# A change to a kernel

A Trainium2 kernel in raw Bass for eight cores. Each change is traced through the code before it is run; then its result is given, and at the end why.

## The inputs

From the reference program:

~~~python
kernel_name = 'mk_xattn_ffn_d1_seqx_r8_41d876'
~~~

The reference program's inputs, by name, type and shape, before any split over the cores:

~~~text
x: float32 [4, 256, 256]
ctx_1024: float32 [4, 256, 128]
L0_xattn_in_proj_w: float32 [256, 128]
L0_xattn_conv_w: float32 [256, 4]
L0_xattn_conv_b: float32 [256]
L0_xattn_x_proj_w: float32 [40, 256]
L0_xattn_dt_proj_w: float32 [256, 8]
L0_xattn_dt_proj_b: float32 [256]
L0_xattn_A_log: float32 [256, 16]
L0_xattn_D: float32 [256]
L0_ffn_wg: float32 [8, 256]
L0_ffn_gate_w: float32 [8, 256, 512]
L0_ffn_up_w: float32 [8, 256, 512]
L0_ffn_down_w: float32 [8, 512, 256]
L0_ffn_shared_gate_w: float32 [256, 512]
L0_ffn_shared_up_w: float32 [256, 512]
L0_ffn_shared_down_w: float32 [512, 256]
~~~

## The kernel

This version passes the check below. Parts that the changes do not touch are left out, as marked.

~~~python
from contextlib import ExitStack
import concourse.bass as bass
from concourse import mybir
F32 = mybir.dt.float32
F32R = mybir.dt.float32r
BF16 = mybir.dt.bfloat16
ALU = mybir.AluOpType
ACT = mybir.ActivationFunctionType
AX_X = mybir.AxisListType.X
P = 128
CORES = 8
B = 4
L = 256
OWN = 128
WIN = 2 * OWN
DM = 128
H = 256
KH = H // P
NS = 16
DR = 8
DC = 4
I = 512
IC = I // P
E = 8
EPS = 1e-5
BC = 2 * NS
R_HIGH, R_DT, R_MID, R_LOW = range(0, P, 2 * NS)
SHARED = E
NG = 4
GROUPS = NS // NG
UNITS = [(k, g) for k in range(KH) for g in range(GROUPS)]
BLOCKS = WIN // P
KINDS = 3
GATE, UP, DOWN = range(KINDS)
TAP_ORDER = [(0, 1), (0, 2), (1, 1), (0, 3), (1, 2), (1, 3)]
MAT = KH * I
EXPERTS = [SHARED] + list(range(E))
STEPS = len(EXPERTS)
RAW = 8
SPLIT = 11
BEFORE = 9
ROUND_AHEAD = 1
SPLIT_AHEAD = 1
assert IC * H == MAT and WIN == L and BLOCKS == 2
def use_order():
    order = []
    for i in range(STEPS + 2):
        if i < STEPS:
            order += [(i, GATE), (i, UP)]
        if i >= 2:
            order.append((i - 2, DOWN))
    return order
ORDER = use_order()
MATS = len(ORDER)
PLACE = {m: n for n, m in enumerate(ORDER)}
ON_VECTOR = {15, 19, 23}
C_CTX = 0
C_INW = C_CTX + DC - 1 + WIN
C_TAPS = C_INW + H
C_CONVB = C_TAPS + KH * DC
C_FIRST = C_CONVB + KH
C_XPW = C_FIRST
C_IDENT = C_XPW + KH * (P + NS)
C_SEL = C_IDENT + P
C_LIVE = C_SEL + NS
C_ALOG = C_LIVE + 1
C_D = C_ALOG + KH * NS
C_RANK = C_D + KH
C_WG = C_RANK + E
C_END = C_WG + KH * E
def build(nc, xz, xo, params, dt_w, weights, out):
    with ExitStack() as stack:
        def sb(name, shape, dt=F32):
            return stack.enter_context(nc.sbuf_tensor(name, shape, dt))
        def sem(name):
            return stack.enter_context(nc.semaphore(name))
        par = sb("par", [P, C_END])
        dtw = sb("dtw", [DR + 1, H])
        xz_sb = sb("xz_sb", [P, KH, H])
        xo_sb = sb("xo_sb", [P, H])
# ... lines 81 to 88 left out
        ident = par[:, C_IDENT:C_SEL]
# ... lines 90 to 101 left out
        conv = sb("conv", [P, KH, WIN])
        tanh_u = sb("tanh_u", [P, KH, WIN])
        u2 = sb("u2", [P, KH, WIN])
# ... lines 105 to 113 left out
        du_t = sb("du_t", [P, KH, BLOCKS, P])
        decay = [sb(f"decay{i}", [P, NG, WIN]) for i in range(2)]
        state = [sb(f"state{i}", [P, NG, WIN]) for i in range(2)]
        part = [sb(f"part{i}", [P, NG, OWN]) for i in range(2)]
        stats = sb("stats", [P, 2 * KH, 6])
        mv = sb("mv", [P, KH + 1, 2])
        neg_half_v = sb("neg_half_v", [P, KH + 1])
        lnv = sb("lnv", [P, KH + 1])
        rstd = sb("rstd", [P, KH + 1])
        nr = sb("nr", [P, KH + 1])
        root = sb("root", [P, KH + 1])
        half_root = sb("half_root", [P, KH])
        shift = sb("shift", [P, KH])
        neg_mean = sb("neg_mean", [P, KH])
        z = sb("z", [P, KH, OWN])
        gate2 = sb("gate2", [P, KH, OWN])
        gate_t = sb("gate_t", [P, H])
        xo_sum = sb("xo_sum", [P, 1])
# ... lines 132 to 143 left out
        both = sb("both", [P, E])
        wts = sb("wts", [P, E + 1])
        def flat(buf, i):
            return buf[:, :, :].rearrange("p n t -> p (n t)")[:, i * I:(i + 1) * I]
# ... lines 148 to 153 left out
        ps_drive = [stack.enter_context(nc.psum_tensor(f"drives{i}", [P, 2 * I], F32)) for i in range(2)]
        bank = [ps_drive[i // 2][:, i % 2 * I:(i % 2 + 1) * I] for i in range(4)]
        bank += [stack.enter_context(nc.psum_tensor(f"bank{i}", [P, I], F32))[:, :] for i in range(4, 8)]
        ps_conv = bank[0:2]
        ps_xdbl = bank[0]
        ps_ut = bank[1].rearrange("p (k b c) -> p k b c", k=KH, b=BLOCKS)
        ps_tanh_z = bank[2][:, 0:H].rearrange("p (k t) -> p k t", k=KH)
        ps_filler = bank[3]
        ps_step = [bank[4 + k][:, 0:BLOCKS * P].rearrange("p (b c) -> p b c", b=BLOCKS) for k in range(KH)]
        ps_c = bank[4]
        ps_gt = bank[5][:, H:]
        ps_y = [bank[5], bank[6]]
        ps_bt = bank[7][:, 0:BLOCKS * NS]
        ps_delta = bank[6:8]
        ps_filler_late = bank[1]
        ps_xct = bank[2:4]
        ps_logits = bank[3][:, 0:E]
        ps_shifted = bank[3][:, 32:32 + E]
# ... lines 172 to 179 left out
        xz_in, xo_in = sem("xz_in"), sem("xo_in")
        w_in = [sem(f"w_in{i}") for i in range(RAW)]
        out_stored = sem("out_stored")
        filler_set, eps_set, ones_set, zeros_set = sem("filler_set"), sem("eps_set"), sem("ones_set"), sem("zeros_set")
# ... lines 184 to 187 left out
        taps_done = [sem(f"taps_done{k}") for k in range(KH)]
        tanh_u_done, u_done = sem("tanh_u_done"), sem("u_done")
        xdbl_done, bt_done, ut_done = sem("xdbl_done"), sem("bt_done"), sem("ut_done")
        dt_rows_done, rows_hi_done, row_rest_done, rows_done = sem("dt_rows_done"), sem("rows_hi_done"), sem("row_rest_done"), sem("rows_done")
        b_t_done, diag_b_done = sem("b_t_done"), sem("diag_b_done")
        dtp_done, abs_done, exp_done, step_w_done, ln_done = sem("dtp_done"), sem("abs_done"), sem("exp_done"), sem("step_w_done"), sem("ln_done")
        q_done, t_done, delta_done, du_done, turned_done = sem("q_done"), sem("t_done"), sem("delta_done"), sem("du_done"), sem("turned_done")
        decay_done, drive_done, scan_done, c_done = sem("decay_done"), sem("drive_done"), sem("scan_done"), sem("c_done")
        part_done, y_done = sem("part_done"), sem("y_done")
        zstats_link, zmv_done, zn_link, z_done = sem("zstats_link"), sem("zmv_done"), sem("zn_link"), sem("z_done")
        vneg_done, shift_done, tanh_z_done, gate2_done = sem("vneg_done"), sem("shift_done"), sem("tanh_z_done"), sem("gate2_done")
        root_done, lnv_done, rstd_done = sem("root_done"), sem("lnv_done"), sem("rstd_done")
        gt_done, gate_t_done = sem("gt_done"), sem("gate_t_done")
        xo_sum_done, gated_y_done, sum0_done, mean_done = sem("xo_sum_done"), sem("gated_y_done"), sem("sum0_done"), sem("mean_done")
# ... lines 202 to 211 left out
        def lo_ready(n):
            if n in ON_VECTOR:
                return lo_vector, sum(m in ON_VECTOR for m in range(n + 1))
            return lo_pool, sum(m not in ON_VECTOR for m in range(n + 1))
        block = stack.enter_context(nc.Block())
        @block.sync
        def _(sp):
            sp.dma_start(par[:, 0:C_FIRST], params[:, 0:C_FIRST]).then_inc(par_in, 16)
            sp.dma_start(par[:, C_FIRST:], params[:, C_FIRST:]).then_inc(par2_in, 16)
            sp.dma_start(dtw[:, :], dt_w).then_inc(dtw_in, 16)
            sp.dma_start(xo_sb[:, :], xo).then_inc(xo_in, 16)
            for n, (i, m) in enumerate(ORDER):
                if n >= RAW:
                    sp.wait_ge(*lo_ready(n - RAW))
                sp.dma_start(w_raw[n % RAW][:, :], weights[EXPERTS[i], m]).then_inc(w_in[n % RAW], 16)
            sp.wait_ge(result_done, 1)
            sp.dma_start(out, result[:, :]).then_inc(out_stored, 16)
            sp.wait_ge(out_stored, 16)
        @block.tensor
        def _(pe):
            def keep_warm(count, bank_of=ps_filler, cols=I):
                for _ in range(count):
                    nc.tensor.matmul(bank_of[:, 0:cols], filler[:, 0:P], filler[:, 0:cols], start=True, stop=True)
# ... lines 235 to 242 left out
                keep_warm(2, cols=3 * P)
            def turn_u(k):
                for b in range(BLOCKS):
                    mm = nc.tensor.transpose(ps_ut[:, k, b, :], u2[:, k, b * P:(b + 1) * P], ident)
                mm.then_inc(ut_done, 1)
            pe.wait_ge(par2_in, 16)
            for k in range(KH):
                pe.wait_ge(u_done, k + 1)
                mm = nc.tensor.matmul(ps_xdbl[:, 0:WIN], xp_w[:, k, 0:P], u2[:, k, :], start=(k == 0), stop=(k == KH - 1))
                if k == 0:
                    turn_u(0)
            mm.then_inc(xdbl_done, 1)
            for b in range(BLOCKS):
                for k in range(KH):
                    mm = nc.tensor.matmul(ps_bt[:, b * NS:(b + 1) * NS], u2[:, k, b * P:(b + 1) * P], xp_w[:, k, P:P + NS],
                                          start=(b == 0 and k == 0), stop=(k == KH - 1), skip_group_check=True)
            mm.then_inc(bt_done, 1)
            pe.wait_ge(dt_rows_done, 1)
            pe.wait_ge(dtw_in, 16)
            for k in range(KH):
                for b in range(BLOCKS):
                    mm = nc.tensor.matmul(ps_step[k][:, b, :], dt_rows[:, b * P:(b + 1) * P], dtw[:, k * P:(k + 1) * P],
                                          start=(b == 0), stop=True, skip_group_check=True)
                mm.then_inc(dtp_done, 1)
            turn_u(1)
            def turn_delta(k):
                pe.wait_ge(delta_done, k + 1)
                for b in range(BLOCKS):
                    mm = nc.tensor.transpose(ps_delta[k][:, b * P:(b + 1) * P], delta_t[:, k, b, :], ident)
                mm.then_inc(turned_done, 1)
            def drives(u):
                k, g = UNITS[u]
                pe.wait_ge(diag_b_done, g + 1)
                pe.wait_ge(du_done, k + 1)
                if u >= 2:
                    pe.wait_ge(scan_done, u - 1)
                some = NG // 2
                for half in range(2):
                    to = ps_drive[1 - u % 2][:, half * I:(half + 1) * I].rearrange("p (n b t) -> p n b t", n=some, b=BLOCKS)
                    first = g * NG + half * some
                    for b in range(BLOCKS):
                        mm = nc.tensor.matmul(to[:, :, b, :], du_t[:, k, b, :], diag_b[:, b, first:first + some, :],
                                              start=(b == 0), stop=True, skip_group_check=True)
                mm.then_inc(drive_done, 1)
            def spread_c(u):
                k, g = UNITS[u]
                if u >= 1:
                    pe.wait_ge(part_done, u)
                for n in range(NG):
                    c = g * NG + n
                    mm = nc.tensor.matmul(ps_c[:, n * OWN:(n + 1) * OWN], sel[:, c:c + 1].to_broadcast([P, P]),
                                          rows[:, :], start=(n == 0), stop=True, skip_group_check=True)
                mm.then_inc(c_done, 1)
            def skip(k):
                nc.tensor.matmul(ps_y[k][:, 0:P], u2[:, k, OWN:], diag_d[:, k, :], start=True, stop=False,
                                 skip_group_check=True)
            def add_states(u):
                k, g = UNITS[u]
                pe.wait_ge(part_done, u + 1)
                for n in range(NG):
                    mm = nc.tensor.matmul(ps_y[k][:, 0:P], part[u % 2][:, n, :], ident, start=False,
                                          stop=(g == GROUPS - 1 and n == NG - 1), is_transpose=True, skip_group_check=True)
                mm.then_inc(y_done, 1)
            turn_delta(0)
            pe.wait_ge(rows_done, 1)
            pe.wait_ge(sel_done, 1)
            spread_c(0)
            pe.wait_ge(gate2_done, 1)
            drives(0)
            pe.wait_ge(b_t_done, 1)
            turn_delta(1)
            for k in range(KH):
                mm = nc.tensor.transpose(ps_gt[:, k * P:(k + 1) * P], gate2[:, k, :], ident)
            mm.then_inc(gt_done, 1)
            pe.wait_ge(du_done, KH)
            drives(1)
            pe.wait_ge(diag_d_done, 1)
            pe.wait_ge(gate_t_done, 1)
            skip(0)
            for u in range(len(UNITS)):
                if u + 2 < len(UNITS):
                    drives(u + 2)
                if u == GROUPS:
                    pe.wait_ge(decay_done, GROUPS)
                    skip(1)
                add_states(u)
                if u + 1 < len(UNITS):
                    spread_c(u + 1)
            pe.wait_ge(gated_y_done, KH)
            keep_warm(3, ps_filler_late)
            for k in range(KH):
                pe.wait_ge(xc_done, k + 1)
                nc.tensor.transpose(ps_xct[k][:, 0:P], xc[:, k * P:(k + 1) * P], ident).then_inc(xct_done, 1)
            def logits():
                pe.wait_ge(xc_t_done, KH)
                for k in range(KH):
                    mm = nc.tensor.matmul(ps_logits, xc_t[:, k, :], wg[:, k, :], start=(k == 0), stop=(k == KH - 1))
                mm.then_inc(logits_done, 1)
            def project(i, m):
                n = PLACE[i, m]
# ... lines 343 to 359 left out
            def turn(i):
                pe.wait_ge(hid_done, i + 1)
                if i >= 2:
                    pe.wait_ge(hid_lo_done, i - 1)
                else:
                    pe.wait_ge(xc_t_done, KH)
                for c in range(IC):
                    mm = nc.tensor.transpose(ps_hid[i % 2][:, c * P:(c + 1) * P], hid[i % 2][:, c * P:(c + 1) * P], ident)
                mm.then_inc(hidt_done, 1)
            def down(i):
                n = PLACE[i, DOWN]
                s = n % SPLIT
                pe.wait_ge(w_hi_done, n + 1)
                pe.wait_ge(hid_hi_done, i + 1)
                low_terms = [(hid_hi, w_lo), (hid_lo, w_hi)]
                todo = [(hid_hi, w_hi)] + (low_terms if i else low_terms[::-1])
                for a, (h, w) in enumerate(todo):
                    if w is w_lo:
                        pe.wait_ge(*lo_ready(n))
                    if h is hid_lo:
                        pe.wait_ge(hid_lo_done, i + 1)
                    for c in range(IC):
                        mm = nc.tensor.matmul(ps_out, h[i % 2][:, c, :], w[s][:, c * H:(c + 1) * H],
                                              start=(i == 0 and a == 0 and c == 0),
                                              stop=(i == STEPS - 1 and a == len(todo) - 1 and c == IC - 1),
                                              skip_group_check=True)
                mm.then_inc(mat_used, 1)
# ... lines 387 to 395 left out
                    down(i - 2)
        @block.scalar
        def _(act):
            act.dma_start(xz_sb[:, :, :], xz.rearrange("(k p) h -> p k h", p=P)).then_inc(xz_in, 16)
            def split_hi(n):
                act.wait_ge(w_in[n % RAW], 16 * (n // RAW + 1))
                if n >= SPLIT:
                    act.wait_ge(mat_used, n - SPLIT + 1)
                nc.scalar.copy(w_hi[n % SPLIT][:, :], w_raw[n % RAW][:, :]).then_inc(w_hi_done, 1)
            def variance_log(at):
                nc.scalar.activation(lnv[:, at], mv[:, at, 1], ACT.Ln, bias=eps[:, :]).then_inc(lnv_done, 1)
            def inverse_root(at, count):
                act.wait_ge(lnv_done, count)
                nc.scalar.activation(rstd[:, at], lnv[:, at], ACT.Exp, scale=-0.5).then_inc(rstd_done, 1)
            def tables(name):
                act.preload_act_table_set(name)
            tables("natural_log_exp_and_others")
            act.wait_ge(par_in, 16)
            for k in range(KH):
                act.wait_ge(xin_done, k + 1)
                nc.scalar.activation(conv[:, k, :], ps_conv[k][:, 0:WIN], ACT.Identity, bias=conv_b[:, k:k + 1],
                                     scale=taps[:, k, 0:1]).then_inc(tap0_done, 1)
            act.wait_ge(eps_set, 1)
            act.wait_ge(zmv_done, 1)
            variance_log(slice(0, KH))
            act.wait_ge(par2_in, 16)
            nc.scalar.activation(a_neg[:, :], a_log, ACT.Exp).then_inc(a_exp_done, 1)
            inverse_root(slice(0, KH), 1)
            tables("exp_and_others")
            for k in range(KH):
                act.wait_ge(taps_done[k], DC - 1)
                nc.scalar.activation(tanh_u[:, k, :], conv[:, k, :], ACT.Tanh, scale=0.5).then_inc(tanh_u_done, 1)
            act.wait_ge(shift_done, 1)
            act.wait_ge(xz_in, 16)
            for k in range(KH):
                nc.scalar.activation(ps_tanh_z[:, k, :], xz_sb[:, k, 0:OWN], ACT.Tanh, bias=shift[:, k:k + 1],
                                     scale=half_root[:, k:k + 1]).then_inc(tanh_z_done, 1)
            tables("natural_log_exp_and_others")
            act.wait_ge(dt_rows_done, 1)
            nc.scalar.mul(rows[:, :], ps_xdbl[:, OWN:WIN], 0.5).then_inc(rows_hi_done, 1)
            act.wait_ge(bt_done, 1)
            act.wait_ge(live_done, 1)
            nc.scalar.mul(b_t[:, 0, :], ps_bt[:, 0:NS], live_half[:, :])
            nc.scalar.mul(b_t[:, 1, :], ps_bt[:, NS:], 0.5).then_inc(b_t_done, 1)
            def step_size(k):
                act.wait_ge(dtp_done, k + 1)
                nc.scalar.activation(step_abs[:, k, :, :], ps_step[k], ACT.Abs).then_inc(abs_done, 1)
            def step_exp(k):
                act.wait_ge(abs_done, k + 1)
                nc.scalar.activation(step_e[:, k, :, :], step_abs[:, k, :, :], ACT.Exp, scale=-1.0).then_inc(exp_done, 1)
            def step_1e(k):
                act.wait_ge(exp_done, k + 1)
                nc.scalar.activation(step_w[:, k, :, :], step_e[:, k, :, :], ACT.Identity, bias=1.0).then_inc(step_w_done, 1)
            def step_log(k):
                act.wait_ge(exp_done, k + 1)
                nc.scalar.activation(step_ln[:, k, :, :], step_e[:, k, :, :], ACT.Ln, bias=1.0).then_inc(ln_done, 1)
            step_size(0)
            step_exp(0)
# ... lines 454 to 456 left out
            step_exp(1)
            step_1e(1)
            step_log(1)
            def decays(u):
                k, g = UNITS[u]
                if u >= 2:
                    act.wait_ge(scan_done, u - 1)
                for n in range(NG):
                    c = k * NS + g * NG + n
                    ins = nc.scalar.activation(decay[u % 2][:, n, 1:], ps_delta[k][:, 1:WIN], ACT.Exp, scale=a_neg[:, c:c + 1])
                ins.then_inc(decay_done, 1)
            act.wait_ge(zeros_set, 1)
            act.wait_ge(a_neg_done, 1)
            split = 0
            for u, (k, g) in enumerate(UNITS):
                act.wait_ge(turned_done, k + 1)
                decays(u)
                if u == 0:
                    act.wait_ge(gt_done, 1)
                    nc.scalar.mul(gate_t[:, :], ps_gt, 0.5).then_inc(gate_t_done, 1)
                else:
                    split_hi(split)
                    split += 1
            while split < BEFORE:
                split_hi(split)
                split += 1
# ... lines 483 to 511 left out
        def _(pool):
            nc.gpsimd.memset(filler[:, :], 1.0).then_inc(filler_set, 1)
            nc.gpsimd.memset(eps[:, :], EPS).then_inc(eps_set, 1)
            nc.gpsimd.memset(dt_rows[:, :], 1.0).then_inc(ones_set, 1)
            nc.gpsimd.memset(decay[0][:, :, 0:1], 0.0)
            nc.gpsimd.memset(decay[1][:, :, 0:1], 0.0).then_inc(zeros_set, 1)
            pool.wait_ge(par2_in, 16)
            nc.gpsimd.tensor_copy(sel[:, :], par[:, C_SEL:C_LIVE]).then_inc(sel_done, 1)
            nc.gpsimd.tensor_scalar(live_half[:, :], live, 0.5, None, ALU.mult).then_inc(live_done, 1)
            pool.wait_ge(a_exp_done, 1)
            nc.gpsimd.tensor_scalar(a_neg[:, :], a_neg[:, :], -1.0, None, ALU.mult).then_inc(a_neg_done, 1)
            y, v, c, r = rstd[:, 0:KH], neg_half_v[:, 0:KH], nr[:, 0:KH], root[:, 0:KH]
            pool.wait_ge(vneg_done, 1)
            pool.wait_ge(rstd_done, 1)
            nc.gpsimd.tensor_tensor(c, y, v, ALU.mult).then_inc(zn_link, 1)
            pool.wait_ge(zn_link, 1)
            nc.gpsimd.tensor_tensor(c, c, y, ALU.mult).then_inc(zn_link, 1)
            pool.wait_ge(zn_link, 2)
            nc.gpsimd.tensor_scalar(c, c, 1.5, None, ALU.add).then_inc(zn_link, 1)
            pool.wait_ge(zn_link, 3)
            nc.gpsimd.tensor_tensor(r, c, y, ALU.mult).then_inc(root_done, 1)
            pool.wait_ge(root_done, 1)
            nc.gpsimd.tensor_scalar(half_root[:, :], r, 0.5, None, ALU.mult).then_inc(zn_link, 1)
            pool.wait_ge(zn_link, 4)
            nc.gpsimd.tensor_tensor(shift[:, :], neg_mean[:, :], half_root[:, :], ALU.mult).then_inc(shift_done, 1)
            def b_diagonals(g):
                for b in range(BLOCKS):
                    ins = nc.gpsimd.tensor_tensor(diag_b[:, b, g * NG:(g + 1) * NG, :],
                                                  ident.unsqueeze(1).to_broadcast([P, NG, P]),
                                                  b_t[:, b, g * NG:(g + 1) * NG].unsqueeze(2).to_broadcast([P, NG, P]), ALU.mult)
                ins.then_inc(diag_b_done, 1)
            def split_lo(n):
                pool.wait_ge(w_hi_done, n + 1)
                nc.gpsimd.tensor_tensor(w_lo[n % SPLIT][:, :], w_raw[n % RAW][:, :], w_hi[n % SPLIT][:, :].bitcast(F32),
                                        ALU.subtract).then_inc(lo_pool, 1)
            nc.gpsimd.tensor_scalar(d_half[:, :], d_skip, 0.5, None, ALU.mult).then_inc(d_half_done, 1)
            pool.wait_ge(b_t_done, 1)
            b_diagonals(0)
            b_diagonals(1)
            pool.wait_ge(d_half_done, 1)
            nc.gpsimd.tensor_tensor(diag_d[:, :, :], ident.unsqueeze(1).to_broadcast([P, KH, P]),
                                    d_half[:, :].unsqueeze(2).to_broadcast([P, KH, P]), ALU.mult).then_inc(diag_d_done, 1)
            b_diagonals(2)
            b_diagonals(3)
            for n in range(MATS):
                if n not in ON_VECTOR:
                    split_lo(n)
        @block.vector
        def _(dve):
            links = {}
            def link(ins, chain):
                links[chain.name] = links.get(chain.name, 0) + 1
                ins.then_inc(chain, 1)
                dve.wait_ge(chain, links[chain.name])
            def split_lo(n):
                dve.wait_ge(w_hi_done, n + 1)
                nc.vector.tensor_tensor(w_lo[n % SPLIT][:, :], w_raw[n % RAW][:, :], w_hi[n % SPLIT][:, :].bitcast(F32),
                                        ALU.subtract).then_inc(lo_vector, 1)
            dve.wait_ge(xz_in, 16)
            for k in range(KH):
                ins = nc.vector.bn_stats(stats[:, k, :], xz_sb[:, k, :])
            link(ins, zstats_link)
            for k in range(KH):
                ins = nc.vector.bn_aggr(mv[:, k, :], stats[:, k, :])
            ins.then_inc(zmv_done, 1)
            def norm_terms():
                dve.wait_ge(zmv_done, 1)
                nc.vector.tensor_scalar(neg_mean[:, :], mv[:, 0:KH, 0], -1.0, None, ALU.mult)
                nc.vector.tensor_scalar(neg_half_v[:, 0:KH], mv[:, 0:KH, 1], EPS, -0.5, ALU.add, ALU.mult).then_inc(vneg_done, 1)
            for k, j in TAP_ORDER:
                if j == 1:
                    dve.wait_ge(tap0_done, k + 1)
                else:
                    dve.wait_ge(taps_done[k], j - 1)
                nc.vector.scalar_tensor_tensor(out=conv[:, k, :], in0=ps_conv[k][:, j:j + WIN],
                                               scalar=taps[:, k, j:j + 1], in1=conv[:, k, :], op0=ALU.mult,
                                               op1=ALU.add).then_inc(taps_done[k], 1)
                if (k, j) == TAP_ORDER[0]:
                    norm_terms()
            for k in range(KH):
                dve.wait_ge(tanh_u_done, k + 1)
                nc.vector.scalar_tensor_tensor(out=u2[:, k, :], in0=tanh_u[:, k, :], scalar=1.0, in1=conv[:, k, :],
                                               op0=ALU.add, op1=ALU.mult).then_inc(u_done, 1)
            dve.wait_ge(root_done, 1)
            for k in range(KH):
                ins = nc.vector.tensor_scalar(z[:, k, :], xz_sb[:, k, 0:OWN], mv[:, k, 0:1], root[:, k:k + 1],
                                              ALU.subtract, ALU.mult)
            ins.then_inc(z_done, 1)
            dve.wait_ge(ones_set, 1)
            dve.wait_ge(xdbl_done, 1)
            nc.vector.tensor_scalar(dt_rows[0:DR, :], ps_xdbl[R_DT:R_DT + DR, 0:WIN], 0.5, None, ALU.mult).then_inc(dt_rows_done, 1)
            dve.wait_ge(z_done, 1)
            dve.wait_ge(tanh_z_done, KH)
            nc.vector.scalar_tensor_tensor(out=gate2[:, :, :], in0=ps_tanh_z, scalar=1.0, in1=z[:, :, :],
                                           op0=ALU.add, op1=ALU.mult).then_inc(gate2_done, 1)
            low = slice(R_MID, P)
            rest_of = ps_xdbl[:, OWN:WIN]
            dve.wait_ge(rows_hi_done, 1)
            link(nc.vector.scalar_tensor_tensor(out=rest_of[low, :], in0=rest_of[low, :], scalar=0.5, in1=rows[low, :],
                                                op0=ALU.mult, op1=ALU.subtract), row_rest_done)
            link(nc.vector.tensor_copy(rows[low, :], rest_of[low, :]), row_rest_done)
            nc.vector.tensor_tensor(rows[R_LOW:, :], rest_of[R_LOW:, :], rows[R_LOW:, :], ALU.subtract).then_inc(rows_done, 1)
            def step_sum(k):
                dve.wait_ge(exp_done, k + 1)
                nc.vector.scalar_tensor_tensor(out=ps_step[k], in0=ps_step[k], scalar=0.0,
                                               in1=step_e[:, k, :, :], op0=ALU.max, op1=ALU.add).then_inc(q_done, 1)
            def step_rest(k):
                dve.wait_ge(step_w_done, k + 1)
                dve.wait_ge(q_done, k + 1)
                nc.vector.scalar_tensor_tensor(out=ps_step[k], in0=step_w[:, k, :, :], scalar=-1.0,
                                               in1=ps_step[k], op0=ALU.add, op1=ALU.subtract).then_inc(t_done, 1)
            def step_total(k):
                dve.wait_ge(ln_done, k + 1)
                dve.wait_ge(t_done, k + 1)
                nc.vector.tensor_tensor(delta_t[:, k, :, :], step_ln[:, k, :, :], ps_step[k],
                                        ALU.subtract).then_inc(delta_done, 1)
            def step_u(k):
                dve.wait_ge(ut_done, KH)
                dve.wait_ge(delta_done, k + 1)
                nc.vector.scalar_tensor_tensor(out=du_t[:, k, :, :], in0=ps_ut[:, k, :, :], scalar=0.5,
                                               in1=delta_t[:, k, :, :], op0=ALU.mult, op1=ALU.mult).then_inc(du_done, 1)
            def scan(u):
                dve.wait_ge(drive_done, u + 1)
                dve.wait_ge(decay_done, u + 1)
                nc.vector.tensor_tensor_scan(state[u % 2][:, :, :].rearrange("p n t -> p (n t)"),
                                             decay[u % 2][:, :, :].rearrange("p n t -> p (n t)"), ps_drive[1 - u % 2][:, :], 0.0,
                                             ALU.mult, ALU.add).then_inc(scan_done, 1)
            def parts(u):
                dve.wait_ge(c_done, u + 1)
                dve.wait_ge(scan_done, u + 1)
                if u >= 2:
                    dve.wait_ge(y_done, u - 1)
                nc.vector.tensor_tensor(part[u % 2][:, :, :], state[u % 2][:, :, OWN:],
                                        ps_c.rearrange("p (n t) -> p n t", n=NG), ALU.mult).then_inc(part_done, 1)
            def gated_y(k):
                at = slice(k * P, (k + 1) * P)
                dve.wait_ge(y_done, (k + 1) * GROUPS)
                nc.vector.scalar_tensor_tensor(out=ps_y[k][:, 0:P], in0=ps_y[k][:, 0:P], scalar=1.0, in1=gate_t[:, at],
                                               op0=ALU.mult, op1=ALU.mult, accum_out=y_sum[:, k:k + 1]).then_inc(gated_y_done, 1)
            step_sum(0)
            step_rest(0)
            step_total(0)
            step_u(0)
            step_sum(1)
            step_rest(1)
            step_total(1)
            step_u(1)
            dve.wait_ge(xo_in, 16)
            nc.vector.tensor_reduce(xo_sum[:, :], xo_sb[:, :], AX_X, ALU.add).then_inc(xo_sum_done, 1)
            dve.wait_ge(zeros_set, 1)
            for u in range(len(UNITS)):
                scan(u)
                if u == GROUPS + 1:
                    dve.wait_ge(gate_t_done, 1)
                    gated_y(0)
                parts(u)
                if u == GROUPS + 1:
                    dve.wait_ge(gated_y_done, 1)
                    dve.wait_ge(xo_sum_done, 1)
                    nc.vector.tensor_scalar(sum0[:, :], y_sum[:, 0:1], xo_sum[:, :], None, ALU.add).then_inc(sum0_done, 1)
            gated_y(1)
            dve.wait_ge(gated_y_done, KH)
            dve.wait_ge(sum0_done, 1)
            nc.vector.tensor_scalar(mean[:, :], y_sum[:, 1:2], sum0[:, :], 1.0 / H, ALU.add, ALU.mult).then_inc(mean_done, 1)
            dve.wait_ge(mean_done, 1)
            for k in range(KH):
# ... lines 678 to 706 left out
            def route(ins):
                link(ins, route_link)
# ... lines 709 to 765 left out
def kernel(x, ctx_1024, L0_xattn_in_proj_w, L0_xattn_conv_w, L0_xattn_conv_b, L0_xattn_x_proj_w,
# ... lines 767 to 771 left out
    def halves(a):
        a = np.asarray(a).reshape(-1, P, int(np.prod(np.shape(a)[1:], dtype=int)))
        return a.transpose(1, 0, 2).reshape(P, -1)
# ... lines 775 to 789 left out
    for core in range(CORES):
        batch, half = divmod(core, 2)
# ... lines 792 to 796 left out
        params = np.concatenate([
# ... lines 798 to 800 left out
            np.tile(np.arange(E, 0, -1, dtype=np.float32), (P, 1)), halves(np.asarray(L0_ffn_wg).T)], axis=1)
# ... lines 802 to 809 left out
    args = [nc.dram_tensor(name, a.shape, mybir.dt.from_np(a.dtype), kind="ExternalInput").ap()
            for name, a in in_maps[0].items()]
    args.append(nc.dram_tensor("out", (OWN, H), F32, kind="ExternalOutput").ap())
# ... lines 813 to 816 left out
~~~

## The check

Each version is built for the chip and then run in the instruction-level simulator with its race detector on. The run must end, and the outputs must be finite and agree with the reference within bounds. A version can fail by a data race, a semaphore race, a deadlock, NaN or inf, wrong values, a read of memory that it has not written, or a refusal by the build. The simulator fills memory that was never written with NaN and refuses most reads of bytes that still belong to an earlier tile. The race detector takes semaphore waits and drains, with what follows from them, as order. Queue order serves between TensorE's matmuls and transposes, except in the row-tile case below; on another engine it does not order a compute instruction's write after an earlier compute instruction's read, whatever the distance. It also counts as data races, when nothing orders them, two engines on one PSUM bank and 32-partition quadrant, reads included; two matmuls from different row tiles of one tiling mode into one bank and quadrant; and two Pool instructions in which different Q7 cores both read or both write the same 16 partitions, the cores being counted from each operand's start partition. A wait on an engine's compute instruction covers its earlier compute instructions. Most reads of SBUF or PSUM bytes last written under another tensor's name are refused, padding included.

## Change 1, to the kernel above

~~~diff
--- before.py
+++ after.py
@@ -38,9 +38,9 @@
 STEPS = len(EXPERTS)
 RAW = 8
 SPLIT = 11
-BEFORE = 9
-ROUND_AHEAD = 1
-SPLIT_AHEAD = 1
+BEFORE = 11
+ROUND_AHEAD = 0
+SPLIT_AHEAD = 0
 assert IC * H == MAT and WIN == L and BLOCKS == 2
 def use_order():
     order = []
@@ -156,16 +156,16 @@
         bank += [stack.enter_context(nc.psum_tensor(f"bank{i}", [P, I], F32))[:, :] for i in range(4, 8)]
         ps_conv = bank[0:2]
         ps_xdbl = bank[0]
-        ps_ut = bank[1].rearrange("p (k b c) -> p k b c", k=KH, b=BLOCKS)
-        ps_tanh_z = bank[2][:, 0:H].rearrange("p (k t) -> p k t", k=KH)
+        ps_ut = [bank[at][:, from_col:from_col + BLOCKS * P].rearrange("p (b c) -> p b c", b=BLOCKS)
+                 for at, from_col in ((1, 0), (7, H))]
+        ps_gt = bank[7][:, H:]
+        ps_tanh_z = ps_gt.rearrange("p (k t) -> p k t", k=KH)
         ps_filler = bank[3]
-        ps_step = [bank[4 + k][:, 0:BLOCKS * P].rearrange("p (b c) -> p b c", b=BLOCKS) for k in range(KH)]
+        ps_step = [bank[at][:, 0:BLOCKS * P].rearrange("p (b c) -> p b c", b=BLOCKS) for at in (4, 7)]
         ps_c = bank[4]
-        ps_gt = bank[5][:, H:]
         ps_y = [bank[5], bank[6]]
-        ps_bt = bank[7][:, 0:BLOCKS * NS]
+        ps_bt = bank[6][:, H:H + BLOCKS * NS]
         ps_delta = bank[6:8]
-        ps_filler_late = bank[1]
         ps_xct = bank[2:4]
         ps_logits = bank[3][:, 0:E]
         ps_shifted = bank[3][:, 32:32 + E]
@@ -192,6 +192,7 @@
         b_t_done, diag_b_done = sem("b_t_done"), sem("diag_b_done")
         dtp_done, abs_done, exp_done, step_w_done, ln_done = sem("dtp_done"), sem("abs_done"), sem("exp_done"), sem("step_w_done"), sem("ln_done")
         q_done, t_done, delta_done, du_done, turned_done = sem("q_done"), sem("t_done"), sem("delta_done"), sem("du_done"), sem("turned_done")
+        half_decay_done, half_drive_done = sem("half_decay_done"), sem("half_drive_done")
         decay_done, drive_done, scan_done, c_done = sem("decay_done"), sem("drive_done"), sem("scan_done"), sem("c_done")
         part_done, y_done = sem("part_done"), sem("y_done")
         zstats_link, zmv_done, zn_link, z_done = sem("zstats_link"), sem("zmv_done"), sem("zn_link"), sem("z_done")
@@ -219,6 +220,7 @@
             sp.dma_start(par[:, 0:C_FIRST], params[:, 0:C_FIRST]).then_inc(par_in, 16)
             sp.dma_start(par[:, C_FIRST:], params[:, C_FIRST:]).then_inc(par2_in, 16)
             sp.dma_start(dtw[:, :], dt_w).then_inc(dtw_in, 16)
+            sp.dma_start(xz_sb[:, :, :], xz.rearrange("(k p) h -> p k h", p=P)).then_inc(xz_in, 16)
             sp.dma_start(xo_sb[:, :], xo).then_inc(xo_in, 16)
             for n, (i, m) in enumerate(ORDER):
                 if n >= RAW:
@@ -243,7 +245,7 @@
                 keep_warm(2, cols=3 * P)
             def turn_u(k):
                 for b in range(BLOCKS):
-                    mm = nc.tensor.transpose(ps_ut[:, k, b, :], u2[:, k, b * P:(b + 1) * P], ident)
+                    mm = nc.tensor.transpose(ps_ut[k][:, b, :], u2[:, k, b * P:(b + 1) * P], ident)
                 mm.then_inc(ut_done, 1)
             pe.wait_ge(par2_in, 16)
             for k in range(KH):
@@ -260,13 +262,19 @@
             pe.wait_ge(dt_rows_done, 1)
             pe.wait_ge(dtw_in, 16)
             for k in range(KH):
+                if k == 1:
+                    turn_u(1)
                 for b in range(BLOCKS):
                     mm = nc.tensor.matmul(ps_step[k][:, b, :], dt_rows[:, b * P:(b + 1) * P], dtw[:, k * P:(k + 1) * P],
                                           start=(b == 0), stop=True, skip_group_check=True)
                 mm.then_inc(dtp_done, 1)
-            turn_u(1)
+            keep_warm(3)
+            for step in (exp_done, q_done, t_done):
+                pe.wait_ge(step, 1)
+                keep_warm(2)
             def turn_delta(k):
                 pe.wait_ge(delta_done, k + 1)
+                pe.wait_ge(b_t_done, 1)
                 for b in range(BLOCKS):
                     mm = nc.tensor.transpose(ps_delta[k][:, b * P:(b + 1) * P], delta_t[:, k, b, :], ident)
                 mm.then_inc(turned_done, 1)
@@ -283,6 +291,8 @@
                     for b in range(BLOCKS):
                         mm = nc.tensor.matmul(to[:, :, b, :], du_t[:, k, b, :], diag_b[:, b, first:first + some, :],
                                               start=(b == 0), stop=True, skip_group_check=True)
+                    if u == 0 and half == 0:
+                        mm.then_inc(half_drive_done, 1)
                 mm.then_inc(drive_done, 1)
             def spread_c(u):
                 k, g = UNITS[u]
@@ -304,32 +314,36 @@
                                           stop=(g == GROUPS - 1 and n == NG - 1), is_transpose=True, skip_group_check=True)
                 mm.then_inc(y_done, 1)
             turn_delta(0)
+            drives(0)
             pe.wait_ge(rows_done, 1)
             pe.wait_ge(sel_done, 1)
             spread_c(0)
-            pe.wait_ge(gate2_done, 1)
-            drives(0)
-            pe.wait_ge(b_t_done, 1)
+            drives(1)
             turn_delta(1)
-            for k in range(KH):
-                mm = nc.tensor.transpose(ps_gt[:, k * P:(k + 1) * P], gate2[:, k, :], ident)
-            mm.then_inc(gt_done, 1)
-            pe.wait_ge(du_done, KH)
-            drives(1)
             pe.wait_ge(diag_d_done, 1)
-            pe.wait_ge(gate_t_done, 1)
             skip(0)
             for u in range(len(UNITS)):
                 if u + 2 < len(UNITS):
                     drives(u + 2)
+                if u == 1:
+                    pe.wait_ge(gate2_done, 1)
+                    for k in range(KH):
+                        mm = nc.tensor.transpose(ps_gt[:, k * P:(k + 1) * P], gate2[:, k, :], ident)
+                    mm.then_inc(gt_done, 1)
                 if u == GROUPS:
                     pe.wait_ge(decay_done, GROUPS)
                     skip(1)
                 add_states(u)
                 if u + 1 < len(UNITS):
                     spread_c(u + 1)
+                if u == len(UNITS) - 2:
+                    pe.wait_ge(scan_done, len(UNITS) - 1)
+                    keep_warm(5)
+                    pe.wait_ge(scan_done, len(UNITS))
+                    keep_warm(3)
+            keep_warm(1)
             pe.wait_ge(gated_y_done, KH)
-            keep_warm(3, ps_filler_late)
+            keep_warm(2)
             for k in range(KH):
                 pe.wait_ge(xc_done, k + 1)
                 nc.tensor.transpose(ps_xct[k][:, 0:P], xc[:, k * P:(k + 1) * P], ident).then_inc(xct_done, 1)
@@ -396,7 +410,6 @@
                     down(i - 2)
         @block.scalar
         def _(act):
-            act.dma_start(xz_sb[:, :, :], xz.rearrange("(k p) h -> p k h", p=P)).then_inc(xz_in, 16)
             def split_hi(n):
                 act.wait_ge(w_in[n % RAW], 16 * (n // RAW + 1))
                 if n >= SPLIT:
@@ -409,28 +422,18 @@
                 nc.scalar.activation(rstd[:, at], lnv[:, at], ACT.Exp, scale=-0.5).then_inc(rstd_done, 1)
             def tables(name):
                 act.preload_act_table_set(name)
-            tables("natural_log_exp_and_others")
+            tables("exp_and_others")
             act.wait_ge(par_in, 16)
             for k in range(KH):
                 act.wait_ge(xin_done, k + 1)
                 nc.scalar.activation(conv[:, k, :], ps_conv[k][:, 0:WIN], ACT.Identity, bias=conv_b[:, k:k + 1],
                                      scale=taps[:, k, 0:1]).then_inc(tap0_done, 1)
-            act.wait_ge(eps_set, 1)
-            act.wait_ge(zmv_done, 1)
-            variance_log(slice(0, KH))
+            for k in range(KH):
+                act.wait_ge(taps_done[k], DC - 1)
+                nc.scalar.activation(tanh_u[:, k, :], conv[:, k, :], ACT.Tanh, scale=0.5).then_inc(tanh_u_done, 1)
+            tables("natural_log_exp_and_others")
             act.wait_ge(par2_in, 16)
             nc.scalar.activation(a_neg[:, :], a_log, ACT.Exp).then_inc(a_exp_done, 1)
-            inverse_root(slice(0, KH), 1)
-            tables("exp_and_others")
-            for k in range(KH):
-                act.wait_ge(taps_done[k], DC - 1)
-                nc.scalar.activation(tanh_u[:, k, :], conv[:, k, :], ACT.Tanh, scale=0.5).then_inc(tanh_u_done, 1)
-            act.wait_ge(shift_done, 1)
-            act.wait_ge(xz_in, 16)
-            for k in range(KH):
-                nc.scalar.activation(ps_tanh_z[:, k, :], xz_sb[:, k, 0:OWN], ACT.Tanh, bias=shift[:, k:k + 1],
-                                     scale=half_root[:, k:k + 1]).then_inc(tanh_z_done, 1)
-            tables("natural_log_exp_and_others")
             act.wait_ge(dt_rows_done, 1)
             nc.scalar.mul(rows[:, :], ps_xdbl[:, OWN:WIN], 0.5).then_inc(rows_hi_done, 1)
             act.wait_ge(bt_done, 1)
@@ -457,6 +460,10 @@
             step_exp(1)
             step_1e(1)
             step_log(1)
+            act.wait_ge(eps_set, 1)
+            act.wait_ge(zmv_done, 1)
+            variance_log(slice(0, KH))
+            inverse_root(slice(0, KH), 1)
             def decays(u):
                 k, g = UNITS[u]
                 if u >= 2:
@@ -464,6 +471,8 @@
                 for n in range(NG):
                     c = k * NS + g * NG + n
                     ins = nc.scalar.activation(decay[u % 2][:, n, 1:], ps_delta[k][:, 1:WIN], ACT.Exp, scale=a_neg[:, c:c + 1])
+                    if u == 0 and n == NG // 2 - 1:
+                        ins.then_inc(half_decay_done, 1)
                 ins.then_inc(decay_done, 1)
             act.wait_ge(zeros_set, 1)
             act.wait_ge(a_neg_done, 1)
@@ -471,12 +480,22 @@
             for u, (k, g) in enumerate(UNITS):
                 act.wait_ge(turned_done, k + 1)
                 decays(u)
-                if u == 0:
+                if u == 1:
+                    tables("exp_and_others")
+                    act.wait_ge(shift_done, 1)
+                    act.wait_ge(xz_in, 16)
+                    act.wait_ge(du_done, KH)
+                    act.wait_ge(turned_done, KH)
+                    for half in range(KH):
+                        nc.scalar.activation(ps_tanh_z[:, half, :], xz_sb[:, half, 0:OWN], ACT.Tanh, bias=shift[:, half:half + 1],
+                                             scale=half_root[:, half:half + 1]).then_inc(tanh_z_done, 1)
+                elif u >= 2:
+                    split_hi(split)
+                    split += 1
+                if u == 2:
                     act.wait_ge(gt_done, 1)
                     nc.scalar.mul(gate_t[:, :], ps_gt, 0.5).then_inc(gate_t_done, 1)
-                else:
-                    split_hi(split)
-                    split += 1
+            tables("natural_log_exp_and_others")
             while split < BEFORE:
                 split_hi(split)
                 split += 1
@@ -520,20 +539,21 @@
             nc.gpsimd.tensor_scalar(live_half[:, :], live, 0.5, None, ALU.mult).then_inc(live_done, 1)
             pool.wait_ge(a_exp_done, 1)
             nc.gpsimd.tensor_scalar(a_neg[:, :], a_neg[:, :], -1.0, None, ALU.mult).then_inc(a_neg_done, 1)
-            y, v, c, r = rstd[:, 0:KH], neg_half_v[:, 0:KH], nr[:, 0:KH], root[:, 0:KH]
-            pool.wait_ge(vneg_done, 1)
-            pool.wait_ge(rstd_done, 1)
-            nc.gpsimd.tensor_tensor(c, y, v, ALU.mult).then_inc(zn_link, 1)
-            pool.wait_ge(zn_link, 1)
-            nc.gpsimd.tensor_tensor(c, c, y, ALU.mult).then_inc(zn_link, 1)
-            pool.wait_ge(zn_link, 2)
-            nc.gpsimd.tensor_scalar(c, c, 1.5, None, ALU.add).then_inc(zn_link, 1)
-            pool.wait_ge(zn_link, 3)
-            nc.gpsimd.tensor_tensor(r, c, y, ALU.mult).then_inc(root_done, 1)
-            pool.wait_ge(root_done, 1)
-            nc.gpsimd.tensor_scalar(half_root[:, :], r, 0.5, None, ALU.mult).then_inc(zn_link, 1)
-            pool.wait_ge(zn_link, 4)
-            nc.gpsimd.tensor_tensor(shift[:, :], neg_mean[:, :], half_root[:, :], ALU.mult).then_inc(shift_done, 1)
+            def z_root():
+                y, v, c, r = rstd[:, 0:KH], neg_half_v[:, 0:KH], nr[:, 0:KH], root[:, 0:KH]
+                pool.wait_ge(vneg_done, 1)
+                pool.wait_ge(rstd_done, 1)
+                nc.gpsimd.tensor_tensor(c, y, v, ALU.mult).then_inc(zn_link, 1)
+                pool.wait_ge(zn_link, 1)
+                nc.gpsimd.tensor_tensor(c, c, y, ALU.mult).then_inc(zn_link, 1)
+                pool.wait_ge(zn_link, 2)
+                nc.gpsimd.tensor_scalar(c, c, 1.5, None, ALU.add).then_inc(zn_link, 1)
+                pool.wait_ge(zn_link, 3)
+                nc.gpsimd.tensor_tensor(r, c, y, ALU.mult).then_inc(root_done, 1)
+                pool.wait_ge(root_done, 1)
+                nc.gpsimd.tensor_scalar(half_root[:, :], r, 0.5, None, ALU.mult).then_inc(zn_link, 1)
+                pool.wait_ge(zn_link, 4)
+                nc.gpsimd.tensor_tensor(shift[:, :], neg_mean[:, :], half_root[:, :], ALU.mult).then_inc(shift_done, 1)
             def b_diagonals(g):
                 for b in range(BLOCKS):
                     ins = nc.gpsimd.tensor_tensor(diag_b[:, b, g * NG:(g + 1) * NG, :],
@@ -551,6 +571,7 @@
             pool.wait_ge(d_half_done, 1)
             nc.gpsimd.tensor_tensor(diag_d[:, :, :], ident.unsqueeze(1).to_broadcast([P, KH, P]),
                                     d_half[:, :].unsqueeze(2).to_broadcast([P, KH, P]), ALU.mult).then_inc(diag_d_done, 1)
+            z_root()
             b_diagonals(2)
             b_diagonals(3)
             for n in range(MATS):
@@ -567,17 +588,6 @@
                 dve.wait_ge(w_hi_done, n + 1)
                 nc.vector.tensor_tensor(w_lo[n % SPLIT][:, :], w_raw[n % RAW][:, :], w_hi[n % SPLIT][:, :].bitcast(F32),
                                         ALU.subtract).then_inc(lo_vector, 1)
-            dve.wait_ge(xz_in, 16)
-            for k in range(KH):
-                ins = nc.vector.bn_stats(stats[:, k, :], xz_sb[:, k, :])
-            link(ins, zstats_link)
-            for k in range(KH):
-                ins = nc.vector.bn_aggr(mv[:, k, :], stats[:, k, :])
-            ins.then_inc(zmv_done, 1)
-            def norm_terms():
-                dve.wait_ge(zmv_done, 1)
-                nc.vector.tensor_scalar(neg_mean[:, :], mv[:, 0:KH, 0], -1.0, None, ALU.mult)
-                nc.vector.tensor_scalar(neg_half_v[:, 0:KH], mv[:, 0:KH, 1], EPS, -0.5, ALU.add, ALU.mult).then_inc(vneg_done, 1)
             for k, j in TAP_ORDER:
                 if j == 1:
                     dve.wait_ge(tap0_done, k + 1)
@@ -586,24 +596,23 @@
                 nc.vector.scalar_tensor_tensor(out=conv[:, k, :], in0=ps_conv[k][:, j:j + WIN],
                                                scalar=taps[:, k, j:j + 1], in1=conv[:, k, :], op0=ALU.mult,
                                                op1=ALU.add).then_inc(taps_done[k], 1)
-                if (k, j) == TAP_ORDER[0]:
-                    norm_terms()
             for k in range(KH):
                 dve.wait_ge(tanh_u_done, k + 1)
                 nc.vector.scalar_tensor_tensor(out=u2[:, k, :], in0=tanh_u[:, k, :], scalar=1.0, in1=conv[:, k, :],
                                                op0=ALU.add, op1=ALU.mult).then_inc(u_done, 1)
-            dve.wait_ge(root_done, 1)
-            for k in range(KH):
-                ins = nc.vector.tensor_scalar(z[:, k, :], xz_sb[:, k, 0:OWN], mv[:, k, 0:1], root[:, k:k + 1],
-                                              ALU.subtract, ALU.mult)
-            ins.then_inc(z_done, 1)
+            dve.wait_ge(xz_in, 16)
+            for k in range(KH):
+                ins = nc.vector.bn_stats(stats[:, k, :], xz_sb[:, k, :])
+            link(ins, zstats_link)
+            for k in range(KH):
+                ins = nc.vector.bn_aggr(mv[:, k, :], stats[:, k, :])
+            ins.then_inc(zmv_done, 1)
             dve.wait_ge(ones_set, 1)
             dve.wait_ge(xdbl_done, 1)
             nc.vector.tensor_scalar(dt_rows[0:DR, :], ps_xdbl[R_DT:R_DT + DR, 0:WIN], 0.5, None, ALU.mult).then_inc(dt_rows_done, 1)
-            dve.wait_ge(z_done, 1)
-            dve.wait_ge(tanh_z_done, KH)
-            nc.vector.scalar_tensor_tensor(out=gate2[:, :, :], in0=ps_tanh_z, scalar=1.0, in1=z[:, :, :],
-                                           op0=ALU.add, op1=ALU.mult).then_inc(gate2_done, 1)
+            dve.wait_ge(zmv_done, 1)
+            nc.vector.tensor_scalar(neg_mean[:, :], mv[:, 0:KH, 0], -1.0, None, ALU.mult)
+            nc.vector.tensor_scalar(neg_half_v[:, 0:KH], mv[:, 0:KH, 1], EPS, -0.5, ALU.add, ALU.mult).then_inc(vneg_done, 1)
             low = slice(R_MID, P)
             rest_of = ps_xdbl[:, OWN:WIN]
             dve.wait_ge(rows_hi_done, 1)
@@ -626,9 +635,9 @@
                 nc.vector.tensor_tensor(delta_t[:, k, :, :], step_ln[:, k, :, :], ps_step[k],
                                         ALU.subtract).then_inc(delta_done, 1)
             def step_u(k):
-                dve.wait_ge(ut_done, KH)
+                dve.wait_ge(ut_done, k + 1)
                 dve.wait_ge(delta_done, k + 1)
-                nc.vector.scalar_tensor_tensor(out=du_t[:, k, :, :], in0=ps_ut[:, k, :, :], scalar=0.5,
+                nc.vector.scalar_tensor_tensor(out=du_t[:, k, :, :], in0=ps_ut[k], scalar=0.5,
                                                in1=delta_t[:, k, :, :], op0=ALU.mult, op1=ALU.mult).then_inc(du_done, 1)
             def scan(u):
                 dve.wait_ge(drive_done, u + 1)
@@ -648,19 +657,46 @@
                 dve.wait_ge(y_done, (k + 1) * GROUPS)
                 nc.vector.scalar_tensor_tensor(out=ps_y[k][:, 0:P], in0=ps_y[k][:, 0:P], scalar=1.0, in1=gate_t[:, at],
                                                op0=ALU.mult, op1=ALU.mult, accum_out=y_sum[:, k:k + 1]).then_inc(gated_y_done, 1)
+            def normed_z():
+                dve.wait_ge(root_done, 1)
+                for k in range(KH):
+                    ins = nc.vector.tensor_scalar(z[:, k, :], xz_sb[:, k, 0:OWN], mv[:, k, 0:1], root[:, k:k + 1],
+                                                  ALU.subtract, ALU.mult)
+                ins.then_inc(z_done, 1)
+            def gate_of_z():
+                dve.wait_ge(z_done, 1)
+                dve.wait_ge(tanh_z_done, KH)
+                nc.vector.scalar_tensor_tensor(out=gate2[:, :, :], in0=ps_tanh_z, scalar=1.0, in1=z[:, :, :],
+                                               op0=ALU.add, op1=ALU.mult).then_inc(gate2_done, 1)
+            def first_scan(half):
+                some = slice(half * NG // 2, (half + 1) * NG // 2)
+                dve.wait_ge(*((drive_done, 1) if half else (half_drive_done, 1)))
+                dve.wait_ge(*((decay_done, 1) if half else (half_decay_done, 1)))
+                ins = nc.vector.tensor_tensor_scan(state[0][:, some, :].rearrange("p n t -> p (n t)"),
+                                                   decay[0][:, some, :].rearrange("p n t -> p (n t)"),
+                                                   ps_drive[1][:, half * I:(half + 1) * I], 0.0, ALU.mult, ALU.add)
+                if half:
+                    ins.then_inc(scan_done, 1)
             step_sum(0)
             step_rest(0)
             step_total(0)
             step_u(0)
             step_sum(1)
             step_rest(1)
+            dve.wait_ge(zeros_set, 1)
+            first_scan(0)
             step_total(1)
             step_u(1)
-            dve.wait_ge(xo_in, 16)
-            nc.vector.tensor_reduce(xo_sum[:, :], xo_sb[:, :], AX_X, ALU.add).then_inc(xo_sum_done, 1)
-            dve.wait_ge(zeros_set, 1)
-            for u in range(len(UNITS)):
+            first_scan(1)
+            parts(0)
+            for u in range(1, len(UNITS)):
                 scan(u)
+                if u == 1:
+                    normed_z()
+                if u == 2:
+                    gate_of_z()
+                    dve.wait_ge(xo_in, 16)
+                    nc.vector.tensor_reduce(xo_sum[:, :], xo_sb[:, :], AX_X, ALU.add).then_inc(xo_sum_done, 1)
                 if u == GROUPS + 1:
                     dve.wait_ge(gate_t_done, 1)
                     gated_y(0)
~~~

### Trace

1. Hunks in order.
 - Constants: BEFORE 11, ROUND_AHEAD 0, SPLIT_AHEAD 0.
 - PSUM map: `ps_ut[0]` in bank 1 cols 0:256, `ps_ut[1]` in bank 7 cols 256:512, `ps_gt` and `ps_tanh_z` in bank 7 cols 256:512, `ps_step[1]` in bank 7 cols 0:256, `ps_bt` in bank 6 cols 256:288; late filler removed.
 - New semaphores `half_decay_done`, `half_drive_done`.
 - `xz_sb` load moves from the scalar queue to sync.
 - TensorE: `turn_u(1)` moves before step 1's matmuls; more `keep_warm`; `turn_delta` waits `b_t_done`; `drives(0)` and `drives(1)` go earlier; gate transposes move to u == 1; wait `du_done, KH` removed.
 - ScalarE: z statistics, tanh of z and gate copy move later; table loads change.
 - Pool: the root chain becomes `z_root()`, after `diag_d`.
 - VectorE: z statistics, `normed_z`, `gate_of_z` move; `first_scan` in two halves; `step_u` waits `ut_done, k + 1`; row sum of xo moves to u == 2.

2. Constants. ScalarE splits at u = 2..7, six matrices (0..5), then `while split < BEFORE` takes 6..10. Split 10 waits `w_in[2] >= 32`, so sync must have passed `lo_ready(2)`. Pool does `split_lo(2)` after `w_hi_done >= 3`, which needs nothing from split 10. No cycle is seen. For n < SPLIT = 11 no `mat_used` wait applies. The loops that use the AHEAD constants are left out, so they are not judged.

3. `ps_bt` in bank 6. ScalarE reads it into `b_t` with `b_t_done`. The next TensorE write in bank 6 is `turn_delta(0)`, which now has `pe.wait_ge(b_t_done, 1)`. Closed.

4. `ps_ut[0]` in bank 1, reader `step_u(0)` with `du_done` 1. `drives(1)` writes `ps_drive[0]`, banks 0 and 1, after `pe.wait_ge(du_done, k + 1)` with k = 0. Bank 0 holds `ps_xdbl`, whose last reader increments `rows_done`; TensorE waits for that just before `spread_c(0)`. ScalarE's read of it comes earlier through `rows_hi_done`. Both banks are free.

5. Bank 4. `spread_c(0)` overwrites `ps_step[0]`. `turn_delta(0)` already waited `delta_done >= 1`, the increment of `step_total(0)`, the last reader; ScalarE's Abs is behind it through `exp_done` and `ln_done`. Ordered.

6. Bank 7 while both `ps_ut[1]` and `ps_step[1]` live there. `turn_u(1)` writes cols 256:512, then the k = 1 step matmuls write cols 0:256 with `start=(b == 0)`. That start clears written-bits only, not data, so the transposed u survives. ScalarE's Abs waits `dtp_done >= 2`, and a TensorE increment comes in issue order, so it also covers `turn_u(1)`. VectorE's `step_sum(1)` waits `exp_done >= 2`, after Abs. No clash so far.

7. Does bank 7 stay exclusive when delta 1 is turned? TensorE runs `drives(0)`, `rows_done`, `sel_done`, `spread_c(0)`, `drives(1)`, `turn_delta(1)`. The last waits `delta_done >= 2` and `b_t_done >= 1`, then transposes into `ps_delta[1]`, which is `bank[7]` cols 0:256, all 128 partitions. `delta_done` reaches 2 at the end of `step_total(1)`. VectorE then issues `step_u(1)`: it waits `ut_done >= 2`, `delta_done >= 2`, and reads `in0=ps_ut[k]`, for k = 1 bank 7 cols 256:512, all partitions. Its increment takes `du_done` to 2.

8. Is there any edge between those two? TensorE's waits before `turn_delta(1)`: `drives(0)` and `drives(1)` both have k = 0 and so need only `du_done >= 1`; `diag_b_done` comes from Pool, which waits on nothing of `step_u(1)`; `rows_done` is earlier. The line `pe.wait_ge(du_done, KH)` is deleted, and it stood after `turn_delta(1)` anyway. In the old layout `ps_ut` was wholly in bank 1, so it did not matter there. In the other direction, `step_u(1)` waits on no `turned_done`. The same increment, `delta_done` 2, releases both. The PSUM page of the Trainium skill says that a TensorE write and a VectorE read in one bank and quadrant collide even at disjoint columns. Thus nothing orders them, and the columns being disjoint gives no shelter.

9. Could an earlier event force the order in practice? `first_scan(0)` sits before `step_total(1)` and waits for `half_drive_done` and `half_decay_done`; that only delays `delta_done` 2. TensorE may by then have finished `drives(1)` and be standing at `delta_done >= 2`, which makes overlap likely. The ScalarE tanh write has waits `du_done, KH` and `turned_done, KH`, but it is a third access and orders nothing between the first two.

10. The later bank 7 users. Tanh of z writes cols 256:512 after both waits. `gate_of_z` reads after `tanh_z_done >= 2`; TensorE's gate transposes wait `gate2_done`; ScalarE copies after `gt_done` at u = 2. `decays(4)` reads bank 7 on the same ScalarE queue afterwards. These close.

11. Progress around u = 1. TensorE issues `drives(2)` (scan_done 1), `spread_c(1)`, `drives(3)` (scan_done 2, diag_b_done 4), then waits `gate2_done`. VectorE reaches `scan(2)` with drive 3 and decay 3, then `gate_of_z`. `normed_z` needs `root_done`; Pool's `z_root` needs `rstd_done`, issued by ScalarE before the decays. ScalarE's `decays(2)` needs scan_done 1. Every wait has an earlier producer, so no deadlock.

12. Split scan. Half 0 reads bank 2 and decay rows 0 and 1 while TensorE may write bank 3 and ScalarE rows 2 and 3: disjoint banks and bytes. Each half begins on a row with decay 0 at column 0, set by Pool and waited for by `zeros_set`, so an initial 0.0 gives the same values.

13. Filler in bank 3. At u = 6 the wait `scan_done >= 7` covers `scan(6)`, reader of banks 2 and 3; `scan(7)` reads banks 0 and 1. The early fillers precede `drives(0)` on TensorE. Clear.

14. Weighing. The single fault found is the unordered pair on bank 7: TensorE's `turn_delta(1)` against VectorE's `step_u(1)`, both released by `delta_done` 2. The check counts two engines on one bank and quadrant, reads included, as a data race. No hang or unwritten read is seen before it. The forecast is a data race.

Verdict before the run: it fails with a data race (chance of passing: 5 in 100).

### Result

The version failed with a data race.

~~~text
PsumBankConflict: PSUM bank conflict (core 0): PE WRITE(bank7) and the earlier DVE READ(bank7) both use PSUM bank 7, partitions 0-31, and nothing orders them: the earlier instruction is DVE instruction #27 and engine PE is only synchronized with DVE instructions through #26.
Prior Instruction I-1080 : DVE TensorScalarPtr wait:S[delta_done]>=2 out=[dt.float32@du_t_set+256:[[512, 128], [1, 256]]] in=[dt.float32@bank7_set+256:[[512, 128], [1, 256]], 0.5, dt.float32@delta_t_set+256:[[512, 128], [1, 256]]] op0=AluOpType.mult reverse0=False op1=AluOpType.mult reverse1=False apply_transpose=False is_tensor_scalar_addr=False is_scalar_tensor_tensor=True is_tensor_tensor_scan=False negate_second_output=False  update:S[du_done]++1
Current Instruction I-194 :  PE Matmult wait:S[b_t_done]>=1 out=[dt.float32@bank7_set:[[512, 128], [1, 128]]] in=[dt.float32@par_set+813:[[1016, 128], [1, 128]], dt.float32@delta_t_set+256:[[512, 128], [1, 128]]] start_tensor_calc=True stop_tensor_calc=True is_transpose=True tile_size=(128, 128) tile_position=(0, 0) 
~~~

## Trying a fix

Steps 7 and 8 found this. The PE write is `turn_delta(1)` into bank 7; DVE instruction #27 is `step_u(1)` reading `ps_ut[1]` at column 256, while `delta_done` covers only through #26. `turn_delta` must wait for `du_done` too.

~~~diff
--- before.py
+++ after.py
@@ -275,4 +275,5 @@
             def turn_delta(k):
                 pe.wait_ge(delta_done, k + 1)
+                pe.wait_ge(du_done, k + 1)
                 pe.wait_ge(b_t_done, 1)
                 for b in range(BLOCKS):
~~~

`du_done` at 2 comes from `step_u(1)` itself, so the bank 7 read ends before the transpose. No cycle arises: `step_u(1)` needs `turn_u(1)`, `delta_done` and the first half scan, all of which precede this wait on TensorE. For k = 0 `drives(0)` needs the same count anyway. The remaining risk is a second fault in the later bank 7 sharing or in the unprinted loops with the new AHEAD constants. Chance of passing: 82 in 100.

The patched version passed the check.

The pass confirms that waiting for `step_u(1)` itself closes the bank 7 pair; the patched version was not run on a chip. It cures the fault but orders more than needed: at k = 0 `turn_delta(0)`, in bank 6, now waits for `step_u(0)`, an overlap given up, since `drives(0)` asks for that count only after the transpose. The first half scan runs on VectorE; only its TensorE inputs precede the wait. A wait just before `turn_delta(1)` would be narrower.

## Why change 1 failed

By the stated check, two engines on one PSUM bank and 32-partition quadrant race unless ordered, reads included, and a wait for `delta_done` at 2 covers VectorE only up to `step_total(1)`. To put the transpose after the read, TensorE needs a wait that covers `step_u(1)`: its own increment, or one that follows from its completion. Before the change `step_u(1)` read bank 1, and TensorE waited for `du_done` at KH before `drives(1)` overwrote it.

A run on a chip could go wrong too: the PSUM page of the Trainium skill reports wrong data read when such accesses overlap.

The trace in hindsight. The forecast of a data race was right, and steps 7 and 8 decided it: step 7 named the exact pair, and step 8 listed TensorE's waits before `turn_delta(1)` and found only `du_done >= 1` among those that concern this read.

Step 9's "makes overlap likely" is a guess about timing that the report does not measure. Step 2 left the loops using the AHEAD constants unjudged because their lines are left out.

The patched version differs from the failing one by one added line, which acts in both calls of `turn_delta`. Its pass agrees, in the simulator, with the closings of steps 3 to 6 and 10 to 13 on banks 0, 1, 4, 6 and 7, progress around u = 1, the split scan and the fillers.

To carry over. When a PSUM view moves into another bank, check that each access to the view is ordered against every other engine's reads and writes in that bank and quadrant. A wait that puts a write after the view's last read must cover that read, for example through its own increment or that of a later compute instruction on its engine; the increment of the instruction before it is not enough. Disjoint columns in one bank and quadrant do not separate two engines.
